# A change to a kernel

A Trainium2 kernel in raw Bass. Each change is traced through the code before it is run; then its result is given, and at the end why.

## The inputs

From the reference program:

~~~python
kernel_name = 'mk_conv_preact_d2_conv_nchw256_r4_c5e8cd'
~~~

The reference program's inputs, by name, type and shape:

~~~text
x: float32 [32, 64, 28, 28]
L0_conv_w1: float32 [256, 64, 3, 3]
L0_conv_bn1_scale: float32 [256]
L0_conv_bn1_bias: float32 [256]
L0_conv_bn1_mean: float32 [256]
L0_conv_bn1_var: float32 [256]
L0_conv_w2: float32 [256, 64, 3, 3]
L0_conv_bn2_scale: float32 [256]
L0_conv_bn2_bias: float32 [256]
L0_conv_bn2_mean: float32 [256]
L0_conv_bn2_var: float32 [256]
L0_conv_lambdas: float32 [4]
L1_conv_masks: float32 [8, 128, 128]
L1_conv_conv_w: float32 [1, 3, 7, 7]
L1_conv_in_gamma: float32 [64]
L1_conv_in_beta: float32 [64]
~~~

## The kernel

This version passes the check below. Parts that the changes do not touch are left out, as marked.

~~~python
from contextlib import ExitStack
import numpy as np
import concourse.bass as bass
from concourse import mybir
ALU = mybir.AluOpType
ACT = mybir.ActivationFunctionType
AX_X = mybir.AxisListType.X
F32 = mybir.dt.float32
BF16 = mybir.dt.bfloat16
F16 = mybir.dt.float16
P = 128
B, C, H, W = 32, 64, 28, 28
HW = H * W
HALF = HW // 2
RH = H // 2
TOP = RH + 1
NT = B // 2
G = 4
PW = W + 2
PAD = (H + 2) * PW
KS = 9
CH = 4
CP = CH * W
NJ = H // CH
MB, MH, MW = 8, 128, 128
KW = 7
NCH = 3
EPS = 1e-5
# ... lines 29 to 38 left out
K_RH = K_FIRST
K_ID = K_RH + H
# ... lines 41 to 43 left out
K_RW = K_SEL + 64
K_N = K_RW + CH * CP
Q_SCALE, Q_BIAS, Q_MEAN, Q_VAR, Q_LAM, Q_GAMMA, Q_BETA, Q_N = 0, 4, 8, 12, 16, 18, 19, 20
CLEARED = 5
BIG = 1024
LOW = 512 - HALF
AT_GROUP = 496
AT_ATT = 392
def wait(eng, sem, count):
    if count > 0:
        eng.wait_ge(sem, count)
def has(t):
    return 0 <= t < NT
def build(nc, x, w1, w2, par, scale1, masks, band_w, cst, out):
    x_v = x.rearrange("(t i) c h w -> t (i c) (h w)", i=2)
    out_v = out.rearrange("(t i) c h w -> t (i c) (h w)", i=2)
# ... lines 60 to 63 left out
    with ctx:
        def sb(name, shape, dt):
            return ctx.enter_context(nc.sbuf_tensor(name, shape, dt))
        def sem(name):
            return ctx.enter_context(nc.semaphore(name))
        X = sb("X", [P, NT, HW], F32)
# ... lines 70 to 72 left out
        round1 = sb("round1", [P, HW], F32)
        first = sb("first", [P, 2, HW], F16)
        round2 = sb("round2", [P, 2, HW], F16)
        gate0 = sb("gate0", [P, 2, HW], F16)
        S2 = sb("S2", [P, 2, 2, PAD], F16)
        RD = sb("RD", [P, 2, 2, 2, HW], F16)
        acc0 = sb("acc0", [P, 2, HW], F32)
        mask_b = sb("mask_b", [P, 2, HW], F32)
        att_b = sb("att_b", [P, 2, HW], F32)
# ... lines 82 to 87 stand in the diff
        veps = sb("veps", [P, 2, NT], F32)
        nm1 = sb("nm1", [P, NT], F32)
        ve1 = sb("ve1", [P, NT], F32)
        r1 = sb("r1", [P, NT], F32)
        nmr1 = sb("nmr1", [P, NT], F32)
        dm2 = sb("dm2", [P, NT], F32)
        b1 = sb("b1", [P, NT], F32)
        nm2 = sb("nm2", [P, NT], F32)
        ve2 = sb("ve2", [P, NT], F32)
        r2 = sb("r2", [P, NT], F32)
        nmr2 = sb("nmr2", [P, NT], F32)
        ve3 = sb("ve3", [P, NT], F32)
        r3 = sb("r3", [P, NT], F32)
        nsc3 = sb("nsc3", [P, NT], F32)
        sc3 = sb("sc3", [P, NT], F32)
        bi3 = sb("bi3", [P, NT], F32)
# ... lines 104 to 108 left out
        cs = sb("cs", [P, K_N], F32)
# ... lines 110 to 125 left out
        part = sb("part", [P, 3, 2], BF16)
# ... lines 127 to 129 left out
        g5 = sb("g5", [P, 2], F32)
        ng5 = sb("ng5", [P, 1], F32)
        mhalf = sb("mhalf", [P, 8], F32)
# ... lines 133 to 150 left out
        big = [ctx.enter_context(nc.psum_tensor(f"big{i}", [P, BIG], F32)) for i in range(3)]
        small = [ctx.enter_context(nc.psum_tensor(f"small{i}", [P, 512], F32)) for i in range(2)]
        SLOT = {"c2_0": 0, "c1_1": 0, "c1_0": 1, "y": 1, "c2_1": 2, "join": 2}
        def sums(name, first_half=0, halves=2):
            at = LOW + HALF * first_half
            return big[SLOT[name]][:, at:at + halves * HALF]
        def c1(t, q):
            return "c2_1" if t == 0 and q == 1 else f"c1_{q}"
        def inside(padded, row=0, rows=H):
            at = padded[:, PW + 1 + row * PW:PW + 1 + (row + rows - 1) * PW + W]
            return bass.AP(at.tensor, at.offset, [list(at.ap[0]), [PW, rows], [1, W]])
        def group1_at(n):
            a, z = BATCHES[n]
            at = AT_GROUP if n < 3 else AT_GROUP - 16
# ... lines 165 to 170 stand in the diff
            sem(n) for n in ("w2_in", "par_in", "cst_in", "mask_in", "band_in"))
        cst_rest, row_in, half_ones = sem("cst_rest"), sem("row_in"), sem("half_ones")
        row_signed, row_spread, ones_ready = sem("row_signed"), sem("row_spread"), sem("ones_ready")
        top1, parted_top, gated_top = sem("top1"), sem("parted_top"), sem("gated_top")
        w1_signs, w1_ready, join_ready = sem("w1_signs"), sem("w1_ready"), sem("join_ready")
        scale_sign = sem("scale_sign")
        w2_signs, w2_sums, w2_flips, w2_ready, col_read = (
            sem(n) for n in ("w2_signs", "w2_sums", "w2_flips", "w2_ready", "col_read"))
        cleared, prep, prep_pow, bn1_ready = sem("cleared"), sem("prep"), sem("prep_pow"), sem("bn1_ready")
# ... lines 180 to 184 left out
        stats = [sem(f"stats{i}") for i in range(3)]
        local = [sem(f"local{i}") for i in range(3)]
        group1, group2 = sem("group1"), sem("group2")
        mean1, mean2 = sem("mean1"), sem("mean2")
        steps1, steps2 = sem("steps1"), sem("steps2")
        var1, var2 = sem("var1"), sem("var2")
        rstd1, rstd2, shift2 = sem("rstd1"), sem("rstd2"), sem("shift2")
        bias1, shift1, square1 = sem("bias1"), sem("shift1"), sem("square1")
# ... lines 193 to 195 left out
        conv2_done, rounded2, whole2, split = sem("conv2_done"), sem("rounded2"), sem("whole2"), sem("split")
        y_done, y_added, block_relu, x1_ready = (
            sem(n) for n in ("y_done", "y_added", "block_relu", "x1_ready"))
        mask_bc = [sem(f"mask_bc{i}") for i in range(2)]
        norm2, u_ready, turned, maxed, pooled, mask_col = (
            sem(n) for n in ("norm2", "u_ready", "turned", "maxed", "pooled", "mask_col"))
        att_done, sigm, att_stored = sem("att_done"), sem("sigm"), sem("att_stored")
        warm_ready, att_spread, picks_ready = sem("warm_ready"), sem("att_spread"), sem("picks_ready")
        att_bc = [sem(f"att_bc{i}") for i in range(2)]
        o_ready, o_last = sem("o_ready"), sem("o_last")
# ... lines 206 to 220 stand in the diff
            def load_x(t):
                if has(t):
                    sp.dma_start(X[:, t, :], x_v[t]).then_inc(x_in[t], 16)
            def load_mask(t):
                if not has(t):
                    return
                wait(sp, u_ready, t - 1)
                for i in range(2):
                    sp.dma_start(mask_b[64 * i:64 * i + 64, t % 2, :],
                                 m_dram[t * 2 + i].partition_broadcast(64)).then_inc(mask_bc[t % 2], 16)
            def store_attention(t):
                if has(t) and t % 2:
                    sp.wait_ge(sigm, t // 2 + 1)
                    sp.dma_start(a_group[t // 2], att_s[:, :]).then_inc(att_stored, 16)
            def load_attention(t):
                if not has(t):
                    return
                sp.wait_ge(att_stored, (t // 2 + 1) * 16)
                wait(sp, o_ready, t - 1)
                for i in range(2):
# ... lines 241 to 253 stand in the diff
                sp.dma_start(w1f[:, q, :], w1[q]).then_inc(w1_in[q], 16)
            sp.dma_start(w2f, w2).then_inc(w2_in, 16)
            load_x(1)
            sp.dma_start(cs[:, K_FIRST:K_N], cst[:, K_FIRST:K_N]).then_inc(cst_rest, 16)
            sp.dma_start(mfull, masks.rearrange("b h w -> h b w")).then_inc(mask_in, 16)
            load_x(2)
            load_x(3)
            sp.dma_start(band[:, :, :], band_w).then_inc(band_in, 16)
# ... lines 262 to 267 left out
            sp.wait_ge(mask_stored, 32)
# ... lines 269 to 273 left out
                    load_attention(k - 4)
                    load_attention(k - 3)
                store_out(k - 7)
# ... lines 277 to 285 stand in the diff
                flat = S2[:, :, :, :].rearrange("p a q n -> p (a q) n")
                inside = flat[:, :, 2 * PW - 1:2 * PW + 1]
                sides = bass.AP(inside.tensor, inside.offset, [list(inside.ap[0]), list(inside.ap[1]),
# ... lines 289 to 339 left out
            def power2(t):
                if not has(t):
                    return
                pool.wait_ge(var2, t + 1)
                pool.tensor_tensor(r2[:, t:t + 1], ve2[:, t:t + 1], mhalf[:, 0:1], ALU.pow).then_inc(rstd2, 1)
                pool.wait_ge(rstd2, t + 1)
                pool.tensor_tensor(nmr2[:, t:t + 1], nm2[:, t:t + 1], r2[:, t:t + 1], ALU.mult).then_inc(shift2, 1)
            def make_u(t):
                if has(t):
                    pool.wait_ge(norm2, t + 1)
                    pool.wait_ge(mask_bc[t % 2], (t // 2 + 1) * 32)
                    pool.tensor_tensor(o[:, t, :], o[:, t, :], mask_b[:, t % 2, :], ALU.mult).then_inc(u_ready, 1)
            def mask_column(t):
                if not has(t):
                    return
                if t == 0:
                    pool.wait_ge(mask_mix, 8)
                wait(pool, att_done, t // 2 - 1)
                pool.tensor_copy(red[:, t // 2 % 2, 2, 1:NJ + 1, 2 * (t % 2):2 * (t % 2) + 2].rearrange("p j b -> p b j"),
                                 mT[:, 2 * t:2 * t + 2, :]).then_inc(mask_col, 1)
            def attend(t):
                if has(t):
                    pool.wait_ge(u_ready, t + 1)
                    pool.wait_ge(att_bc[t % 2], (t // 2 + 1) * 32)
                    pool.tensor_tensor(o[:, t, :], o[:, t, :], att_b[:, t % 2, :], ALU.mult).then_inc(o_ready, 1)
            def add_x(t):
                if has(t):
                    pool.wait_ge(block_relu, t + 1)
                    pool.tensor_tensor(X[:, t, :], X[:, t, :], acc0[:, t % 2, :], ALU.add).then_inc(x1_ready, 1)
            def scale3(t):
                if not has(t):
                    return
                one = slice(t, t + 1)
                pool.wait_ge(local[2], t + 1)
                pool.tensor_scalar(ve3[:, one], mv[:, 2, t, 1:2], EPS, None, ALU.add).then_inc(var3, 1)
                pool.wait_ge(var3, t + 1)
                pool.tensor_tensor(r3[:, one], ve3[:, one], mhalf[:, 0:1], ALU.pow).then_inc(rstd3, 1)
                pool.wait_ge(rstd3, t + 1)
                pool.tensor_tensor(nsc3[:, one], r3[:, one], ng5[:, :], ALU.mult).then_inc(nscale3, 1)
                pool.wait_ge(nscale3, t + 1)
# ... lines 380 to 385 stand in the diff
                    pool.tensor_tensor(o[:, t, :], o[:, t, :], X[:, t, :], ALU.add).then_inc(fin_added, 1)
            pool.memset(mhalf[:, :], -0.5).then_inc(half_ready, 1)
            pool.memset(E[:, :, :], 0.0).then_inc(cleared, 1)
            pool.wait_ge(half_ready, 1)
            pool.wait_ge(prep, 1)
            pool.tensor_tensor(rs[:, :], pv[:, :], mhalf[:, 0:4], ALU.pow).then_inc(prep_pow, 1)
# ... lines 392 to 397 left out
            mix_weights()
            make_bias1(0)
            make_bias1(1)
# ... lines 401 to 407 stand in the diff
                last_sum(k - 7)
                power2(k - 1)
                mask_column(k - 1)
                if k in BATCH_STEP:
# ... lines 412 to 432 stand in the diff
                if not has(t):
                    return
                act.wait_ge(mean1, batch(t) + 1)
                wait(act, joined, t)
                act.activation(signs[:, :], X[:, t, :], ACT.Sign, bias=nm1[:, t:t + 1]).then_inc(signed, 1)
# ... lines 438 to 452 left out
            def round_sums1(t, q):
                act.wait_ge(conv1_done, t * 2 + q + 1)
                wait(act, whole1, t * 2 + q)
                act.activation(round1[:, :], sums(c1(t, q)), ACT.Copy, bias=ROUND, scale=1.0 / IMG)\
                   .then_inc(rounded1, 1)
                act.wait_ge(rounded1, t * 2 + q + 1)
                wait(act, parted1, t * 2 + q - 1)
                wait(act, gated0, t * 2 + q - 1)
                if t == 0:
                    act.activation(first[:, q, 0:TOP * W], round1[:, 0:TOP * W], ACT.Copy, bias=-ROUND)\
                       .then_inc(top1, 1)
                    act.activation(first[:, q, TOP * W:HW], round1[:, TOP * W:HW], ACT.Copy, bias=-ROUND)\
                       .then_inc(whole1, 1)
                    return
                act.activation(first[:, q, :], round1[:, :], ACT.Copy, bias=-ROUND).then_inc(whole1, 1)
            def round_sums2(t, hh):
                if not has(t):
                    return
                act.wait_ge(conv2_done, t * 2 + hh + 1)
                wait(act, whole2, t * 2 + hh - 1)
                wait(act, split, t * 2 + hh - 1)
                act.activation(round2[:, hh, :], sums(f"c2_{hh}"), ACT.Copy, bias=BASE - MID).then_inc(rounded2, 1)
            def move_back(t, hh):
                if not has(t):
                    return
                act.wait_ge(rounded2, t * 2 + hh + 1)
                wait(act, y_done, (t - 2) * 2 + hh + 1)
                act.activation(RD[:, t % 2, hh, 0, :], round2[:, hh, :], ACT.Copy, bias=-BASE).then_inc(whole2, 1)
            def relu_block(t):
                if has(t):
                    act.wait_ge(y_added, t + 1)
                    act.wait_ge(bias1, batch(t) + 1)
                    act.activation(acc0[:, t % 2, :], acc0[:, t % 2, :], ACT.Relu, bias=b1[:, t:t + 1])\
                       .then_inc(block_relu, 1)
            def normalise2(t):
                if has(t):
                    act.wait_ge(shift2, t + 1)
                    act.activation(o[:, t, :], X[:, t, :], ACT.Identity, bias=nmr2[:, t:t + 1],
                                   scale=r2[:, t:t + 1]).then_inc(norm2, 1)
            def sigmoid(t):
# ... lines 493 to 499 stand in the diff
                               .to_broadcast([4 * NJ, 4 * NJ, 64]), ACT.Copy).then_inc(picks_ready, 1)
            def last_relu(t):
                if has(t):
# ... lines 503 to 508 stand in the diff
                   .then_inc(w1_signs, 1)
            act.dma_start(prm[:, :], par).then_inc(par_in, 16)
            act.dma_start(scale_row[:, :], scale1.unsqueeze(0)).then_inc(row_in, 16)
            act.wait_ge(half_ready, 1)
            act.activation(idle[:, :], mhalf[:, 0:4], ACT.Sign)
# ... lines 514 to 516 left out
            act.activation(scale_s[:, :], small[0][:, 0:2 * P], ACT.Copy).then_inc(scale_sign, 1)
# ... lines 518 to 522 left out
            act.activation(w2s[:, :, :].rearrange("p s o -> p (s o)"), w2f, ACT.Sign).then_inc(w2_signs, 1)
            for q in range(2):
# ... lines 525 to 562 stand in the diff
                    dve.wait_ge(x_in[t], 16)
                    stats_of(t, 0, X[:, t, :])
            def stats_x1(t):
                if has(t):
                    dve.wait_ge(x1_ready, t + 1)
# ... lines 568 to 578 stand in the diff
                dve.tensor_scalar(veps[:, n, a:z], ps[:, 1, :], EPS, None, ALU.add).then_inc(chain, 1)
                dve.tensor_tensor(dm[:, n, a:z], mv[:, n, a:z, 0], ps[:, 0, :], ALU.subtract).then_inc(chain, 1)
                dve.wait_ge(chain, 2 * count)
                if z - a == 1:
                    dve.scalar_tensor_tensor(ve[:, a:z], dm[:, n, a:z], dm[:, n, a:z], veps[:, n, a:z],
                                             ALU.mult, ALU.add).then_inc(var, 1)
                    return
                dve.tensor_tensor(dm2[:, a:z], dm[:, n, a:z], dm[:, n, a:z], ALU.mult).then_inc(square1, 1)
                dve.wait_ge(square1, count - 2)
                dve.tensor_tensor(ve[:, a:z], dm2[:, a:z], veps[:, n, a:z], ALU.add).then_inc(var, 1)
# ... lines 589 to 593 left out
            def terms2(t):
                if has(t):
                    dve.wait_ge(group2, t + 1)
                    group_terms(1, t, t + 1, group2_at(), nm2, ve2, mean2, steps2, t + 1, var2)
            def gates(t, q):
                row = TOP if t == 0 else 0
                at = row * W
# ... lines 601 to 603 left out
                ps = sums(c1(t, q))[:, at:HW]
# ... lines 605 to 611 left out
            def gates_top(q):
# ... lines 613 to 615 left out
                ps = sums(c1(0, q))[:, 0:n]
# ... lines 617 to 621 left out
            def split_sums(t, hh):
                if has(t):
                    dve.wait_ge(rounded2, t * 2 + hh + 1)
                    wait(dve, y_done, (t - 2) * 2 + hh + 1)
                    dve.scalar_tensor_tensor(RD[:, t % 2, hh, 1, :], round2[:, hh, :], BASE, sums(f"c2_{hh}"),
                                             ALU.subtract, ALU.subtract).then_inc(split, 1)
            def finish_block(t):
                if has(t):
                    dve.wait_ge(y_done, 2 * t + 2)
                    dve.wait_ge(rstd1, batch(t) + 1)
# ... lines 632 to 663 stand in the diff
                ins.then_inc(prep, 1)
                dve.wait_ge(prep, n_prep[0])
            def scales():
                dve.wait_ge(prep_pow, 1)
                link(dve.tensor_tensor(inv[:, :], prm[:, Q_SCALE:Q_SCALE + 4], rs[:, :], ALU.mult))
                link(dve.tensor_tensor(mshift[:, :], prm[:, Q_MEAN:Q_MEAN + 4], inv[:, :], ALU.mult))
# ... lines 670 to 756 left out
            flip_columns()
            keep_beta()
# ... lines 759 to 765 stand in the diff
                    stats_x(3)
                stats_x1(k - 1)
                if k == 1:
                    keep_mask_rows()
                reduce_chunks(k - 2, 0)
# ... lines 771 to 774 left out
                split_sums(k, 1)
# ... lines 776 to 780 left out
                terms2(k - 1)
# ... lines 782 to 787 left out
                    mix_masks()
                reduce_chunks(k - 2, 1)
# ... lines 790 to 813 stand in the diff
                a, z = BATCHES[n]
                pe.wait_ge(local[0], z)
                wait(pe, var1, n)
                if n >= 3:
                    k = next(k for k in BATCH_STEP if BATCH_STEP[k] == n)
                    wait(pe, pooled, 3 * (k - 1) - 4)
                    pe.wait_ge(var2, k - 1)
                pe.matmul(group1_at(n), cs[:, K_PAIR:K_PAIR + P],
                          mv[:, 0, a:z, :].rearrange("p t m -> p (t m)"), start=True, stop=True).then_inc(group1, 1)
            def group_2(t):
                if not has(t):
                    return
                pe.wait_ge(local[1], t + 1)
                wait(pe, pooled, 3 * t - 4)
                pe.matmul(group2_at(), cs[:, K_PAIR:K_PAIR + P], mv[:, 1, t, :], start=True, stop=True)\
                  .then_inc(group2, 1)
            def join(t):
# ... lines 831 to 838 left out
                for hh in range(2):
                    dst = small[hh][:, 0:HALF] if t == 1 else sums("join", hh, 1)
                    mm = pe.matmul(dst, join_w[:, :], signs[:, HALF * hh:HALF * (hh + 1)],
                                   start=True, stop=True)
                mm.then_inc(joined, 1)
            def window(row0, dy, dx, src):
                at = (row0 + dy) * PW + dx
                return bass.AP(src.tensor, src.offset + at, [list(src.ap[0]), [PW, RH], [1, W]])
            def conv1(t, q):
                pe.wait_ge(packed, t + 1)
                if q == 0:
                    wait(pe, y_added, t - 1)
                    wait(pe, gated, 2 * t - 1)
                else:
                    wait(pe, split, 2 * t - 1)
                acc = big[SLOT[c1(t, q)]]
                for s in range(KS):
                    for hh in range(2):
                        mm = pe.matmul(acc[:, LOW + HALF * hh:LOW + HALF * (hh + 1)],
                                       w1t[64 * hh:64 * hh + 64, q, s, :],
                                       window(RH * hh, s // 3, s % 3, E[64 * hh:64 * hh + 64, t % 2, :]),
                                       start=(s == 0), stop=(s == KS - 1))
                mm.then_inc(conv1_done, 1)
            def conv2(t, hh):
# ... lines 863 to 871 left out
                for s in range(9):
                    if t == 0 and hh == 0 and s == 5:
                        pe.wait_ge(w2_ready, 2)
                    for r in range(2):
                        for q in range(2):
                            mm = pe.matmul(acc[64 * q:64 * q + 64, LOW + HALF * r:LOW + HALF * (r + 1)],
# ... lines 878 to 881 left out
            def mix(t, hh):
                if not has(t):
                    return
                pe.wait_ge(split, 2 * t + hh + 1)
                if has(t + 1):
                    pe.wait_ge(gated, 2 * t + 3)
                pe.wait_ge(whole2, 2 * t + hh + 1)
                if t == 0 and hh == 0:
                    pe.wait_ge(mix_ready, 12)
                at = LOW + HALF * hh
                for m in range(6):
                    r, n = m // 3, m % 3
                    for i in range(2):
                        mm = pe.matmul(big[SLOT["y"]][64 * i:64 * i + 64, at:at + HALF], wa[:, i, r, n, :],
                                       RD[:, t % 2, hh, i, HALF * r:HALF * (r + 1)],
                                       start=(m == 0), stop=(m == 5))
                mm.then_inc(y_done, 1)
# ... lines 899 to 919 stand in the diff
                    return
                pe.wait_ge(pooled, t * 3 + (4 if t < NT - 3 else 3))
                pe.wait_ge(var1, 3)
                pe.wait_ge(mask_col, t + 1)
                if t == 1:
# ... lines 925 to 931 stand in the diff
                mm.then_inc(att_done, 1)
            def keep_clock(n, bank):
# ... lines 934 to 951 stand in the diff
                for b in range(MB):
                    mm = pe.matmul(small[0][:, b * H:(b + 1) * H], mfull[:, b, :], cs[:, K_RH:K_RH + H],
                                   start=True, stop=True)
                mm.then_inc(mask_h, 1)
            def resize_mask_w():
                pe.wait_ge(mask_hs, 1)
                pe.wait_ge(cst_rest, 16)
                for k in range(CH):
                    mm = pe.matmul(small[0][0:CP, 0:MB * NJ], cs[:, K_RW + CP * k:K_RW + CP * (k + 1)],
                                   mh[:, :, k:H:CH], start=(k == 0), stop=(k == CH - 1))
                mm.then_inc(mask_hw, 1)
            def turn_mask():
                pe.wait_ge(mask_mix, 8)
                pe.wait_ge(mask_hs, 1)
                for g in range(2):
                    mm = pe.matmul(small[0][0:CP, CP * g:CP * (g + 1)],
# ... lines 968 to 970 left out
            def sum_weights(across):
                pe.wait_ge(w2_signs, 1)
                pe.wait_ge(half_ones, 4)
                for s in range(9):
                    if across:
                        mm = pe.matmul(big[0][:, 0:2], w2s[:, s, :], half_w[:, 0:P:64],
                                       start=(s == 0), stop=(s == 8))
                    else:
                        mm = pe.matmul(small[0][:, 0:P], half_w[:, :], w2s[:, s, :],
# ... lines 980 to 1000 left out
            keep_clock(6, big[0])
            pe.wait_ge(w1_ready, 1)
            conv1(0, 0)
            pe.wait_ge(w1_ready, 2)
            conv1(0, 1)
            group_1(1)
            sum_weights(False)
            sum_weights(True)
            fold_beta()
# ... lines 1010 to 1019 stand in the diff
                if k == 1:
                    turn_mask()
                turn(k - 2, 0)
                conv2(k, 1)
                if k == 1:
                    pe.wait_ge(mask_rows, 2)
# ... lines 1026 to 1033 stand in the diff
                for hh in range(2):
                    mix(k, hh)
# ... lines 1036 to 1054 stand in the diff
    inv = f(1.0) / f(n_out / n_in)
    kernel = max(inv, f(1.0))
    at = (np.arange(n_out, dtype=f) + f(0.5)) * inv - f(0.5)
    w = np.maximum(f(0), f(1) - np.abs(at[None, :] - np.arange(n_in, dtype=f)[:, None]) / kernel)
    return (w / w.sum(axis=0, keepdims=True)).astype(f)
def constants():
    cst = np.zeros((P, K_N), np.float32)
    cst[:, K_ID:K_ID + P] = np.eye(P)
# ... lines 1063 to 1083 left out
    for at, one, two in ((Q_SCALE, L0_conv_bn1_scale, L0_conv_bn2_scale), (Q_BIAS, L0_conv_bn1_bias, L0_conv_bn2_bias),
                         (Q_MEAN, L0_conv_bn1_mean, L0_conv_bn2_mean), (Q_VAR, L0_conv_bn1_var, L0_conv_bn2_var)):
# ... lines 1086 to 1113 left out
~~~

## The check

Each version is built for the chip and then run in the instruction-level simulator with its race detector on. The run must end, and the outputs must be finite and agree with the reference within bounds. A version can fail by a data race, a semaphore race, a deadlock, NaN or inf, wrong values, a read of memory that it has not written, or a refusal by the build. The simulator fills memory that was never written with NaN and refuses most reads of bytes that still belong to an earlier tile. The race detector takes semaphore waits and drains, with what follows from them, as order. Queue order serves between TensorE's matmuls and transposes, except in the row-tile case below; on another engine it does not order a compute instruction's write after an earlier compute instruction's read, whatever the distance. It also counts as data races, when nothing orders them, two engines on one PSUM bank and 32-partition quadrant, reads included; two matmuls from different row tiles of one tiling mode into one bank and quadrant; and two Pool instructions in which different Q7 cores both read or both write the same 16 partitions, the cores being counted from each operand's start partition. A wait on an engine's compute instruction covers its earlier compute instructions. Most reads of SBUF or PSUM bytes last written under another tensor's name are refused, padding included.

## Change 1, to the kernel above

~~~diff
--- before.py
+++ after.py
@@ -82,6 +82,10 @@
         picks = sb("picks", [4 * NJ, 4 * NJ, 64], F32)
         red = sb("red", [CP, 2, NCH, NJ + 2, 4], F32)
         att_s = sb("att_s", [4 * NJ, CP], F32)
+        turn_w = sb("turn_w", [P, P + 2], F32)
+        r2_sq = sb("r2_sq", [P, 1], F32)
+        r2_g5 = sb("r2_g5", [P, 1], F32)
+        r2_ng5 = sb("r2_ng5", [P, 1], F32)
         bnst = sb("bnst", [P, 3, NT, 2, 6], F32)
         mv = sb("mv", [P, 3, NT, 2], F32)
         dm = sb("dm", [P, 2, NT], F32)
@@ -165,6 +169,8 @@
             return small[1 if n < 3 else 0][:, at:at + 2 * (z - a)]
         def group2_at():
             return small[0][:, AT_GROUP:AT_GROUP + 2]
+        def att_at(t):
+            return (big[0][:, 0:CP] if t == 13 else small[1][:, AT_ATT:AT_ATT + CP])[0:4 * NJ, :]
         x_in = [sem(f"x_in{t}") for t in range(NT)]
         w1_in = [sem(f"w1_in{q}") for q in range(2)]
         w2_in, par_in, cst_in, mask_in, band_in = (
@@ -206,15 +212,33 @@
         var3, rstd3, nscale3, scale3_ready = sem("var3"), sem("rstd3"), sem("nscale3"), sem("scale3_ready")
         fin_relu, fin_added, fin_last = sem("fin_relu"), sem("fin_added"), sem("fin_last")
         stored = sem("stored")
+        halves_added, halves_relu, halves_ready, u_parts = (
+            sem(n) for n in ("halves_added", "halves_relu", "halves_ready", "u_parts"))
+        turn_ready, last_scales, late_var, late_pow, o_halves, last_relus, last_sums = (
+            sem(n) for n in ("turn_ready", "last_scales", "late_var", "late_pow", "o_halves", "last_relus", "last_sums"))
+        scaled_late = {t: sem(f"scaled_late{t}") for t in range(9, NT)}
         BATCHES = [(0, 1), (1, 2), (2, 4), (4, 6), (6, 9), (9, 12), (12, 16)]
         BATCH_STEP = {2: 3, 4: 4, 7: 5, 10: 6}
         X_END = {1: (4, 5), 2: (6,), 3: (7, 8), 4: (10,), 5: (11,), 7: (13,), 9: (15,)}
         X_MID = {4: (9,), 6: (12,), 8: (14,)}
         def batch(t):
             return next(n for n, (a, z) in enumerate(BATCHES) if a <= t < z)
-        POOL_MASKS = NT - 1
-        POOL_ATTENDS = NT - 2
-        POOL_SUMS = NT - 3
+        LAST = NT - 1
+        LATE = NT - 7
+        STATS_ORDER = list(range(NT - 4)) + [15, 12, 14, 13]
+        LATE_POWS = [(9, 10), (10, 12), (15, 16), (12, 13), (14, 15), (13, 14)]
+        VECTOR_SUMS = [15, 12, 13]
+        def nth_stats(t):
+            return STATS_ORDER.index(t)
+        def nth_pow(t):
+            return next(n for n, (a, z) in enumerate(LATE_POWS) if a <= t < z)
+        LAST_BANKS = {14: (small[1], big[0][:, 512:BIG], small[0]),
+                      15: (big[2][:, 0:512], big[2][:, 512:BIG], big[0][:, 0:512])}
+        SPREAD = {14: big[0], 15: big[2]}
+        def turned_at(t, n):
+            return LAST_BANKS[t][n] if t in LAST_BANKS else small[1 - n % 2]
+        def half(m):
+            return slice(HALF * m, HALF * (m + 1))
         block = ctx.enter_context(nc.Block())
         @block.sync
         def _(sp):
@@ -241,13 +265,12 @@
                     sp.dma_start(att_b[64 * i:64 * i + 64, t % 2, :],
                                  a_dram[t * 2 + i].partition_broadcast(64)).then_inc(att_bc[t % 2], 16)
             def store_out(t):
-                if not has(t):
-                    return
-                if t < POOL_SUMS:
+                if has(t):
                     sp.wait_ge(fin_added, t + 1)
-                else:
-                    sp.wait_ge(fin_last, t - POOL_SUMS + 1)
-                sp.dma_start(out_v[t], o[:, t, :]).then_inc(stored, 16)
+                    sp.dma_start(out_v[t], o[:, t, :]).then_inc(stored, 16)
+            def store_last(n, t, part=slice(0, HW)):
+                sp.wait_ge(last_sums, n)
+                sp.dma_start(out_v[t][:, part], o[:, t, part]).then_inc(stored, 16)
             load_x(0)
             sp.dma_start(cs[:, 0:K_FIRST], cst[:, 0:K_FIRST]).then_inc(cst_in, 16)
             for q in range(2):
@@ -277,9 +300,15 @@
             store_attention(13)
             load_attention(12)
             load_attention(13)
-            for t in range(NT - 7, NT):
+            for t in (9, 10, 11):
                 store_out(t)
-            sp.wait_ge(stored, NT * 16)
+            store_last(1, 15, half(0))
+            store_last(2, 15, half(1))
+            store_last(3, 12)
+            sp.wait_ge(fin_added, 13)
+            sp.dma_start(out_v[14], o[:, 14, :]).then_inc(stored, 16)
+            store_last(4, 13)
+            sp.wait_ge(stored, (NT + 1) * 16)
         @block.gpsimd
         def _(pool):
             def clear_borders():
@@ -380,6 +409,20 @@
                 pool.tensor_scalar(bi3[:, one], mv[:, 2, t, 0:1], nsc3[:, one], g5[:, 1:2], ALU.mult, ALU.add)\
                     .then_inc(scale3_ready, 1)
                 pool.tensor_scalar(sc3[:, one], nsc3[:, one], -1.0, None, ALU.mult).then_inc(scale3_ready, 1)
+            def late_power(t):
+                n = nth_pow(t)
+                a, z = LATE_POWS[n]
+                pool.wait_ge(late_var, n + 1)
+                pool.tensor_tensor(r3[:, a:z], ve3[:, a:z], mhalf[:, 0:z - a], ALU.pow).then_inc(late_pow, 1)
+            def last_pair_scales():
+                pool.wait_ge(rstd2, NT)
+                one = r2[:, LAST:NT]
+                pool.tensor_tensor(r2_sq[:, :], one, one, ALU.mult).then_inc(last_scales, 1)
+                pool.tensor_tensor(r2_g5[:, :], one, g5[:, 0:1], ALU.mult).then_inc(last_scales, 1)
+                pool.tensor_tensor(r2_ng5[:, :], one, ng5[:, :], ALU.mult).then_inc(last_scales, 1)
+            def sum_14():
+                pool.wait_ge(last_relus, 4)
+                pool.tensor_tensor(o[:, 14, :], o[:, 14, :], X[:, 14, :], ALU.add).then_inc(fin_added, 1)
             def last_sum(t):
                 if has(t):
                     pool.wait_ge(fin_relu, t + 1)
@@ -401,7 +444,7 @@
             power1(2)
             make_bias1(2)
             pool.wait_ge(cleared, CLEARED)
-            for k in range(1, NT):
+            for k in range(1, NT - 1):
                 add_x(k - 1)
                 attend(k - 5)
                 scale3(k - 6)
@@ -412,21 +455,28 @@
                     power1(BATCH_STEP[k])
                     make_bias1(BATCH_STEP[k])
                 make_u(k - 1)
+            add_x(14)
+            attend(10)
+            last_sum(8)
+            power2(14)
+            late_power(9)
+            mask_column(14)
+            mask_column(15)
+            make_u(14)
             attend(11)
-            scale3(10)
+            power2(15)
+            last_pair_scales()
             last_sum(9)
-            power2(15)
-            mask_column(15)
             attend(12)
-            scale3(11)
+            late_power(10)
+            attend(13)
+            late_power(15)
             last_sum(10)
-            attend(13)
-            scale3(12)
+            late_power(12)
             last_sum(11)
-            scale3(13)
-            last_sum(12)
-            scale3(14)
-            scale3(15)
+            late_power(14)
+            late_power(13)
+            sum_14()
         @block.scalar
         def _(act):
             def sign_x(t):
@@ -493,7 +543,7 @@
                 if has(t) and t % 2:
                     act.wait_ge(att_done, t // 2 + 1)
                     wait(act, att_stored, t // 2 * 16)
-                    act.activation(att_s[:, :], small[1][0:4 * NJ, AT_ATT:AT_ATT + CP], ACT.Sigmoid).then_inc(sigm, 1)
+                    act.activation(att_s[:, :], att_at(t), ACT.Sigmoid).then_inc(sigm, 1)
             def repeat_picks():
                 act.wait_ge(cst_rest, 16)
                 act.activation(picks[:, :, :], cs[0:4 * NJ, K_ID:K_ID + 4 * NJ].unsqueeze(2)
@@ -503,6 +553,33 @@
                     act.wait_ge(scale3_ready, 2 * t + 2)
                     act.activation(o[:, t, :], o[:, t, :], ACT.Relu, bias=bi3[:, t:t + 1],
                                    scale=sc3[:, t:t + 1]).then_inc(fin_relu, 1)
+            def relu_halves(m):
+                act.wait_ge(halves_added, m + 1)
+                act.wait_ge(bias1, batch(LAST) + 1)
+                ps = sums("y", m, 1)
+                act.activation(ps, ps, ACT.Relu, bias=b1[:, LAST:NT]).then_inc(halves_relu, 1)
+            def make_turn_w():
+                act.wait_ge(rstd2, NT)
+                act.activation(turn_w[:, :], cs[:, K_ID:K_ID + P + 2], ACT.Copy, scale=r2[:, LAST:NT])\
+                   .then_inc(turn_ready, 1)
+            def scale_late(t):
+                one = slice(t, t + 1)
+                plus, minus = (r2_g5, r2_ng5) if t == LAST else (g5, ng5)
+                if t == LAST:
+                    act.wait_ge(last_scales, 3)
+                act.wait_ge(late_pow, nth_pow(t) + 1)
+                act.wait_ge(local[2], nth_stats(t) + 1)
+                act.activation(nsc3[:, one], r3[:, one], ACT.Copy, scale=minus[:, 0:1]).then_inc(scaled_late[t], 1)
+                act.activation(sc3[:, one], r3[:, one], ACT.Copy, scale=plus[:, 0:1]).then_inc(scaled_late[t], 1)
+                act.wait_ge(scaled_late[t], 1)
+                act.activation(bi3[:, one], mv[:, 2, t, 0:1], ACT.Identity, bias=g5[:, 1:2], scale=nsc3[:, one])\
+                   .then_inc(scaled_late[t], 1)
+                act.wait_ge(scaled_late[t], 3)
+            def late_relu(t, part=slice(0, HW), scale=True):
+                if scale:
+                    scale_late(t)
+                act.activation(o[:, t, part], o[:, t, part], ACT.Relu, bias=bi3[:, t:t + 1], scale=sc3[:, t:t + 1])\
+                   .then_inc(fin_relu if t < NT - 4 else last_relus, 1)
             def sign_w1(q):
                 act.wait_ge(w1_in[q], 16)
                 act.activation(w1s[:, q, :, :].rearrange("p s o -> p (s o)"), w1f[:, q, :], ACT.Sign)\
@@ -525,38 +602,48 @@
                 round_sums1(0, q)
             sign_x(1)
             pack_signs(1)
-            for k in range(NT):
+            for k in range(NT - 1):
                 round_sums2(k, 0)
                 move_back(k, 0)
-                if has(k + 1):
-                    round_sums1(k + 1, 0)
+                round_sums1(k + 1, 0)
                 last_relu(k - 7)
                 round_sums2(k, 1)
                 move_back(k, 1)
-                if has(k + 1):
-                    round_sums1(k + 1, 1)
+                round_sums1(k + 1, 1)
+                if k == 3:
+                    repeat_picks()
                 sigmoid(k - 3)
                 sign_x(k + 2)
                 normalise2(k - 1)
                 pack_signs(k + 2)
                 relu_block(k)
-            last_relu(9)
+            round_sums2(15, 0)
+            move_back(15, 0)
+            last_relu(8)
+            round_sums2(15, 1)
+            move_back(15, 1)
+            relu_halves(0)
+            normalise2(14)
+            relu_halves(1)
+            late_relu(9)
             sigmoid(13)
-            last_relu(10)
-            repeat_picks()
-            normalise2(15)
-            last_relu(11)
-            last_relu(12)
+            make_turn_w()
             sigmoid(15)
-            last_relu(13)
-            last_relu(14)
-            last_relu(15)
+            late_relu(10)
+            late_relu(11)
+            for m in range(2):
+                late_relu(15, half(m), m == 0)
+            late_relu(12)
+            late_relu(14)
+            late_relu(13)
         @block.vector
         def _(dve):
             def stats_of(t, n, src):
                 for i in range(2):
                     dve.bn_stats(bnst[:, n, t, i, :], src[:, HALF * i:HALF * (i + 1)]).then_inc(stats[n], 1)
-                dve.wait_ge(stats[n], 2 * t + 2)
+                add_up(t, n)
+            def add_up(t, n):
+                dve.wait_ge(stats[n], 2 * (nth_stats(t) if n == 2 else t) + 2)
                 dve.bn_aggr(mv[:, n, t, :], bnst[:, n, t, :, :]).then_inc(local[n], 1)
             def stats_x(t):
                 if has(t):
@@ -568,11 +655,18 @@
                     stats_of(t, 1, X[:, t, :])
             def stats_o(t):
                 if has(t):
-                    if t < POOL_ATTENDS:
-                        dve.wait_ge(o_ready, t + 1)
-                    else:
-                        dve.wait_ge(o_last, t - POOL_ATTENDS + 1)
+                    dve.wait_ge(o_ready, t + 1)
                     stats_of(t, 2, o[:, t, :])
+            def late_eps(t):
+                a, z = LATE_POWS[nth_pow(t)]
+                if t < z - 1:
+                    return
+                dve.wait_ge(local[2], nth_stats(t) + 1)
+                if t == LAST:
+                    dve.wait_ge(last_scales, 1)
+                    dve.tensor_scalar(ve3[:, a:z], mv[:, 2, t, 1:2], r2_sq[:, :], EPS, ALU.mult, ALU.add).then_inc(late_var, 1)
+                else:
+                    dve.tensor_scalar(ve3[:, a:z], mv[:, 2, a:z, 1], EPS, None, ALU.add).then_inc(late_var, 1)
             def group_terms(n, a, z, sums_at, nm, ve, mean, chain, count, var):
                 ps = sums_at.rearrange("p (t m) -> p m t", m=2)
                 dve.tensor_scalar(nm[:, a:z], ps[:, 0, :], -1.0, None, ALU.mult).then_inc(mean, 1)
@@ -632,32 +726,48 @@
                     wait(dve, x1_ready, t - 1)
                     dve.scalar_tensor_tensor(acc0[:, t % 2, :], X[:, t, :], r1[:, t:t + 1], sums("y"),
                                              ALU.mult, ALU.add).then_inc(y_added, 1)
-            def add_x(t):
-                dve.wait_ge(block_relu, t + 1)
-                dve.wait_ge(x1_ready, t)
-                dve.tensor_tensor(X[:, t, :], X[:, t, :], acc0[:, t % 2, :], ALU.add).then_inc(x1_ready, 1)
-            def make_u(t):
-                dve.wait_ge(norm2, t + 1)
-                dve.wait_ge(mask_bc[t % 2], (t // 2 + 1) * 32)
-                dve.wait_ge(u_ready, t)
-                dve.tensor_tensor(o[:, t, :], o[:, t, :], mask_b[:, t % 2, :], ALU.mult).then_inc(u_ready, 1)
+            def finish_half(m):
+                ps = sums("y", m, 1)
+                dve.wait_ge(y_done, 2 * LAST + m + 1)
+                dve.wait_ge(rstd1, batch(LAST) + 1)
+                dve.scalar_tensor_tensor(ps, X[:, LAST, half(m)], r1[:, LAST:NT], ps, ALU.mult, ALU.add)\
+                   .then_inc(halves_added, 1)
+            def add_half(m):
+                ps = sums("y", m, 1)
+                dve.wait_ge(halves_relu, m + 1)
+                dve.tensor_tensor(ps, ps, X[:, LAST, half(m)], ALU.add).then_inc(halves_ready, 1)
+                dve.wait_ge(halves_ready, m + 1)
+                dve.bn_stats(bnst[:, 1, LAST, m, :], ps).then_inc(stats[1], 1)
+            def make_u_part(n):
+                a, z = ((0, 3 * CP), (3 * CP, HW))[n]
+                dve.wait_ge(mean2, NT)
+                dve.wait_ge(mask_bc[LAST % 2], (LAST // 2 + 1) * 32)
+                dve.scalar_tensor_tensor(o[:, LAST, a:z], sums("y")[:, a:z], nm2[:, LAST:NT], mask_b[:, LAST % 2, a:z],
+                                         ALU.add, ALU.mult).then_inc(u_parts, 1)
             def reduce_chunks(t, n):
                 if not has(t):
                     return
                 dve.wait_ge(turned, t * 3 + n + 1)
                 wait(dve, att_done, t // 2 - 1)
                 j0, nj = 3 * n, min(3, NJ - 3 * n)
-                ps = small[1 - n % 2][0:CP, 0:nj * (P + 2)].rearrange("p (j m) -> p j m", m=P + 2)
+                ps = turned_at(t, n)[0:CP, 0:nj * (P + 2)].rearrange("p (j m) -> p j m", m=P + 2)
                 dst = [red[:, t // 2 % 2, c, 1 + j0:1 + j0 + nj, 2 * (t % 2):2 * (t % 2) + 2] for c in range(2)]
                 dve.tensor_reduce(dst[1], ps[:, :, 0:P].rearrange("p j (i c) -> p j i c", i=2), AX_X, ALU.max)\
                    .then_inc(maxed, 1)
                 dve.tensor_copy(dst[0], ps[:, :, P:P + 2]).then_inc(pooled, 1)
             def attend_last(t):
-                dve.wait_ge(att_spread, t - POOL_ATTENDS + 1)
-                dve.tensor_tensor(o[:, t, :], o[:, t, :], big[t % 2][:, LOW:LOW + HW], ALU.mult).then_inc(o_last, 1)
-            def last_sum(t):
-                dve.wait_ge(fin_relu, t + 1)
-                dve.tensor_tensor(o[:, t, :], o[:, t, :], X[:, t, :], ALU.add).then_inc(fin_last, 1)
+                n = {15: 0, 14: 1}[t]
+                for m in range(2):
+                    ps = SPREAD[t][:, LOW + HALF * m:LOW + HALF * (m + 1)]
+                    dve.wait_ge(att_spread, 2 * n + m + 1)
+                    dve.tensor_tensor(o[:, t, half(m)], o[:, t, half(m)], ps, ALU.mult).then_inc(o_halves, 1)
+                    dve.wait_ge(o_halves, 2 * n + m + 1)
+                    dve.bn_stats(bnst[:, 2, t, m, :], o[:, t, half(m)]).then_inc(stats[2], 1)
+                add_up(t, 2)
+            def late_sum(t, part=slice(0, HW), n=0):
+                dve.wait_ge(last_relus, n)
+                src = sums("y")[:, part] if t == LAST else X[:, t, part]
+                dve.tensor_tensor(o[:, t, part], o[:, t, part], src, ALU.add).then_inc(last_sums, 1)
             n_prep = [0]
             def link(ins):
                 n_prep[0] += 1
@@ -759,7 +869,7 @@
             for q in range(2):
                 gates(0, q)
             stats_x(2)
-            for k in range(NT):
+            for k in range(NT - 1):
                 stats_o(k - 6)
                 split_sums(k, 0)
                 if k == 0:
@@ -790,24 +900,41 @@
                 reduce_chunks(k - 2, 2)
                 for t in X_END.get(k, ()):
                     stats_x(t)
+            stats_o(9)
+            late_eps(9)
+            split_sums(15, 0)
+            stats_x1(14)
+            reduce_chunks(13, 0)
+            split_sums(15, 1)
+            terms2(14)
+            finish_half(0)
+            reduce_chunks(13, 1)
+            reduce_chunks(13, 2)
+            finish_half(1)
+            for m in range(2):
+                add_half(m)
+            add_up(LAST, 1)
             stats_o(10)
-            add_x(15)
-            stats_x1(15)
-            reduce_chunks(14, 0)
             terms2(15)
+            for n in range(2):
+                make_u_part(n)
+            for t in (14, 15):
+                for n in range(3):
+                    reduce_chunks(t, n)
             stats_o(11)
-            reduce_chunks(14, 1)
-            reduce_chunks(14, 2)
-            make_u(15)
+            late_eps(11)
+            attend_last(15)
+            late_eps(15)
             stats_o(12)
-            for n in range(3):
-                reduce_chunks(15, n)
+            late_eps(12)
+            attend_last(14)
+            late_eps(14)
+            late_sum(15, half(0), 1)
+            late_sum(15, half(1), 2)
             stats_o(13)
-            for t in range(POOL_ATTENDS, NT):
-                attend_last(t)
-                stats_o(t)
-            for t in range(POOL_SUMS, NT):
-                last_sum(t)
+            late_eps(13)
+            late_sum(12, n=3)
+            late_sum(13, n=5)
         @block.tensor
         def _(pe):
             def group_1(n):
@@ -899,21 +1026,32 @@
             def turn(t, n):
                 if not has(t):
                     return
-                if n == 0:
+                if t == LAST:
+                    pe.wait_ge(u_parts, min(n, 1) + 1)
+                    if n == 0:
+                        pe.wait_ge(turn_ready, 1)
+                        pe.wait_ge(split, 2 * NT)
+                    elif n == 2:
+                        wait(pe, sigm, 7)
+                elif t == LAST - 1:
+                    if n == 0:
+                        pe.wait_ge(u_ready, t + 1)
+                        pe.wait_ge(pooled, t * 3)
+                    elif n == 2:
+                        pe.wait_ge(var2, NT)
+                elif n == 0:
                     pe.wait_ge(u_ready, t + 1)
                     wait(pe, var1, 3)
                     wait(pe, pooled, t * 3)
-                    if t == NT - 2:
-                        pe.wait_ge(sigm, t // 2)
                 elif n == 1:
-                    wait(pe, var2, t + 1 if t == 14 else min(t + 2, NT))
+                    wait(pe, var2, t + 2)
                 else:
                     pe.wait_ge(pooled, t * 3 + 1)
                     wait(pe, sigm, t // 2)
                 for j in range(3 * n, min(3 * n + 3, NJ)):
                     at = (j - 3 * n) * (P + 2)
-                    mm = pe.matmul(small[1 - n % 2][0:CP, at:at + P + 2], o[:, t, CP * j:CP * (j + 1)],
-                                   cs[:, K_ID:K_ID + P + 2], start=True, stop=True)
+                    mm = pe.matmul(turned_at(t, n)[0:CP, at:at + P + 2], o[:, t, CP * j:CP * (j + 1)],
+                                   turn_w[:, :] if t == LAST else cs[:, K_ID:K_ID + P + 2], start=True, stop=True)
                 mm.then_inc(turned, 1)
             def attention(t):
                 if not has(t) or t % 2 == 0:
@@ -925,7 +1063,7 @@
                     pe.wait_ge(band_in, 16)
                 for m in range(9):
                     c, dj = m // 3, m % 3
-                    mm = pe.matmul(small[1][0:4 * NJ, AT_ATT:AT_ATT + CP],
+                    mm = pe.matmul(att_at(t),
                                    red[:, t // 2 % 2, c, dj:dj + NJ, :].rearrange("p j b -> p (j b)"),
                                    band[:, m * CH:(m + 1) * CH, :].rearrange("p k w -> p (k w)"),
                                    start=(m == 0), stop=(m == 8))
@@ -934,18 +1072,17 @@
                 for _ in range(n):
                     pe.matmul(bank[:, LOW:512], warm[:, 0:P], warm[:, :], start=True, stop=True)
             def spread_attention(t):
-                if t == POOL_ATTENDS:
+                if t == LAST:
                     pe.wait_ge(picks_ready, 1)
                     pe.wait_ge(sigm, NT // 2)
-                    pe.wait_ge(y_added, NT)
-                for at in range(0, HW, CP):
-                    row = at // CP * 4 + 2 * (t % 2)
-                    for a, b in ((at, min(at + CP, HALF)), (max(at, HALF), at + CP)):
-                        if a < b:
-                            mm = pe.matmul(big[t % 2][:, LOW + a:LOW + b],
-                                           picks[:, row:row + 2, :].rearrange("p r c -> p (r c)"),
-                                           att_s[:, a - at:b - at], start=True, stop=True)
-                mm.then_inc(att_spread, 1)
+                for m in range(2):
+                    lo, hi = HALF * m, HALF * (m + 1)
+                    for j in range(lo // CP, (hi - 1) // CP + 1):
+                        row = 4 * j + 2 * (t % 2)
+                        a, b = max(lo, CP * j), min(hi, CP * (j + 1))
+                        mm = pe.matmul(SPREAD[t][:, LOW + a:LOW + b], picks[:, row:row + 2, :].rearrange("p r c -> p (r c)"),
+                                       att_s[:, a - CP * j:b - CP * j], start=True, stop=True)
+                    mm.then_inc(att_spread, 1)
             def resize_mask():
                 pe.wait_ge(mask_in, 16)
                 pe.wait_ge(packed, 2)
@@ -1010,10 +1147,9 @@
             keep_clock(6, big[0][:, 512:BIG])
             join(1)
             keep_clock(3, big[0][:, 512:BIG])
-            for k in range(NT):
+            for k in range(NT - 1):
                 conv2(k, 0)
-                if has(k + 1):
-                    conv1(k + 1, 0)
+                conv1(k + 1, 0)
                 if k == 0:
                     resize_mask()
                     group_1(2)
@@ -1026,8 +1162,7 @@
                 if k in BATCH_STEP:
                     group_1(BATCH_STEP[k])
                 group_2(k - 1)
-                if has(k + 1):
-                    conv1(k + 1, 1)
+                conv1(k + 1, 1)
                 if k == 0:
                     resize_mask_w()
                 attention(k - 3)
@@ -1036,19 +1171,24 @@
                 turn(k - 2, 1)
                 turn(k - 2, 2)
                 join(k + 2)
+            conv2(15, 0)
+            turn(13, 0)
+            conv2(15, 1)
+            mix(15, 0)
+            group_2(14)
+            turn(13, 1)
+            turn(13, 2)
+            mix(15, 1)
+            keep_clock(3, big[0][:, 0:512])
             attention(13)
+            keep_clock(4, big[0][:, 512:BIG])
+            group_2(15)
             for n in range(3):
                 turn(14, n)
-            pe.wait_ge(split, 2 * NT)
-            keep_clock(8, big[2])
-            group_2(15)
-            keep_clock(10, big[2])
             for n in range(3):
                 turn(15, n)
-            keep_clock(3, big[2])
             attention(15)
-            keep_clock(2, big[2])
-            for t in range(POOL_ATTENDS, NT):
+            for t in (15, 14):
                 spread_attention(t)
 def resize_weights(n_in, n_out):
     f = np.float32
~~~

### Trace

1. Hunks in order.
   - New SBUF: `turn_w`, `r2_sq`, `r2_g5`, `r2_ng5`. `att_at(13)` is big[0] columns 0:112.
   - New semaphores; tables `STATS_ORDER`, `LATE_POWS`, `LAST_BANKS`, `SPREAD`.
   - SP: stores 9 to 11, 15 in halves, 12, 14, 13; final count (NT+1)*16.
   - Pool: loop ends at k=14; tail with `late_power`, `last_pair_scales`, `sum_14`.
   - ACT: `relu_halves`, `make_turn_w`, `scale_late`, `late_relu`; `repeat_picks` moves to k=3.
   - DVE: block 15 finished in place in big[1], `make_u_part`, `late_eps`, half-wise `attend_last`, `late_sum`.
   - PE: new `turn` banks and waits, half-wise spread, new tail.

2. Is block 15's algebra intact? `make_u_part` stores (x1 + nm2)*mask without r2. `turn_w` is the identity block scaled by r2 per partition, and that partition is the contraction dim, so both the channel max and the appended columns see r2*u. Later var(o)*r2_sq + EPS, `sc3 = r3*r2*g5` and `nsc3 = r3*(r2*ng5)` restore the scale, and bi3 = mean*nsc3 + `g5[:, 1:2]`. The values match.

3. Are the out-of-order counters right? DVE does third statistics as 0..11, 15, 12, 14, 13, which is STATS_ORDER; `local[2]` for 15 is 13, 12 is 14, 14 is 15, 13 is 16. `late_eps` runs 9, 11, 15, 12, 14, 13, so late_var is 1..6, and Pool powers come as 9, 10, 15, 12, 14, 13 with n = 0..5. ACT's last_relus: 15a=1, 15b=2, 12=3, 14=4, 13=5; readers use 1, 2, 3, 4 (`sum_14`) and 5. last_sums 1..4 fit `store_last`. fin_added: 0..11 gives 12, `sum_14` gives 13. Stores: 12+2+1+1+1 = 17 = NT+1. Each of these compute semaphores has one incrementing engine, so a count names one instruction.

4. Big[1] in the tail. Half 0 is columns 120:512 (bank 0), half 1 is 512:904 (bank 1). May PE overwrite y(14) early? `mix(15,0)` waits split 31, a DVE instruction queued behind block 14's finish, so y(14) has been read. While PE does `mix(15,1)` in bank 1, DVE `finish_half(0)` is in bank 0. ACT `relu_halves(0)` waits halves_added 1; DVE next touches bank 0 in `add_half(0)`, after halves_relu 1. ACT half 1 overlaps only DVE bank 0. `add_half(1)` waits halves_relu 2, and its halves_ready 2 wait orders `make_u_part`, which spans both banks (336:784). Same-engine reads of nm2 wait mean2 16. The Trainium skill's PSUM page has such conflicts counted by bank and quadrant; none forms.

5. Big[0]. `keep_clock(3, big[0][:, 0:512])` writes 120:512 after `mix(15,1)`, so split and whole2 have passed 31 and both readers of c2_0 are done. `attention(13)` writes 0:112, same bank, PE order, K=112 against 128 rows. Clocking then moves to bank 1 while ACT `sigmoid(13)` reads bank 0. `turn(14,1)` uses bank 1, read only by DVE. `turn(15,2)` goes to bank 0: it waits sigm 7, which is exactly `sigmoid(13)`.

6. small[0] and small[1]. `group_2(14)` waits pooled 38 (chunk (12,1) read). `turn(13,1)` waits var2 15, after `terms2(14)`. `group_2(15)` waits pooled 41, chunk (13,1). `turn(14,2)` into small[0] waits var2 16. `turn(14,0)` into small[1] waits pooled 42; the ACT read of attention 11 there is covered by the sigm 6 wait in `turn(13,2)`. `attention(15)` waits pooled 48, so chunk (14,0) is read.

7. Big[2]. `turn(15,0)` waits split 32, and `mix(15,1)` had waited whole2 32, so ACT and DVE have left c2_1. Spread(15) and spread(14) follow attention(15)'s pooled 48, which frees big[2] and big[0]. Segments for m=0: j=0..3, ending 336:392, i.e. column 512; m=1 starts at a=392, j=3, and ends at 784. Every matmul stays in one bank. DVE reads half m after att_spread 2n+m+1, while PE is in the other bank.

8. Same-engine hazards. ACT: nsc3 waits scaled_late 1, then 3 before the relu; half two of 15 reuses it. DVE: o_halves precede each bn_stats, stats[2] waits 2*nth+2. Pool: rstd2 16 precedes `last_pair_scales`. `att_s` is overwritten by `sigmoid(15)` after att_stored 112. `red` slot 1 for 14 waits att_done 6, the attention(11) reader. mask_b slot 1 is read after mask_bc 256.

9. Does removal of DVE `add_x(15)`, `make_u(15)` leave a waiter? x1_ready is asked up to 15, by `stats_x1(14)`. u_ready is asked up to 15 by `turn(14,0)`; block 15 uses u_parts. norm2 reaches 15, read by `make_u(14)`. o_ready reaches 14 and is asked 14. No waiter is stranded.

10. Deadlock walk. PE `mix(15,0)` needs split 31 and whole2 31: DVE and ACT reach these early. `group_2(14)` needs stats_x1(14), from Pool add_x(14), from relu_block(14). ACT relu_halves(0), then normalise2(14) needs power2(14), from terms2(14), which precedes finish_half(0) on DVE and needs only group_2(14). ACT relu_halves(1) needs finish_half(1) and mix(15,1). DVE add_half, stats_o(10) needs attend(10), whose attention load comes from sigmoid(11). terms2(15) needs group_2(15), past attention(13). Pool power2(15) follows attend(11). ACT make_turn_w comes after sigmoid(13), both satisfiable. DVE reduces 14 and 15, then stats_o(11), attend_last(15): sigmoid(15) needs only store 13. Pool attend(12) and attend(13) precede late_power(15), fed by sigm 7 through SP. late_relu(10), (11), (15), (12), (14), (13) follow late_pow 2, 2, 3, 4, 5, 6. Acyclic. SP's middle loop is left out; its order is unchanged, and Pool keeps the old order around attend(10), last_sum(8), make_u(14).

11. Operand legality. No DVE instruction takes two PSUM tensor inputs: `finish_half` has X and ps, `add_half` ps and X, `make_u_part` ps and mask_b. PSUM writes are fp32. Pool touches only SBUF. ACT Copy with a pointer scale and immediate bias is an ordinary scale operand. The new SBUF tensors hold 532 bytes per partition; the total cannot be formed, with several buffers left out. Eighteen semaphores are added.

12. First reads of new names: turn_w after turn_ready, r2_sq after last_scales 1, r2_g5 and r2_ng5 after last_scales 3, picks after picks_ready. g5/ng5 on ACT: ordered through late_pow, since Pool already used them in scale3.

13. Weighing. No fault was found. The riskiest new access is `turn(15,2)` writing big[0] bank 0, where `sigmoid(13)` reads; `wait(pe, sigm, 7)` closes it. The in-place work in big[1] is closed by halves_added, halves_relu and halves_ready. The forecast is a pass, with residual risk in left-out lines.

Verdict before the run: it passes the check (chance of passing: 85 in 100).

### Result

The version passed the check.

## Why change 1 passed

A near version failed with a data race:

~~~text
PsumBankConflict: PSUM bank conflict (core 0): PE WRITE(small1) and the earlier Activation READ(small1) both use PSUM bank 7, partitions 0-31, and nothing orders them: the earlier instruction is Activation instruction #224 and engine PE is only synchronized with Activation instructions through #219.
Prior Instruction I-1340 : ACT Activation wait:S[att_stored]>=96 out=[dt.float32@att_s_set:[[112, 28], [1, 112]]] in=[dt.float32@small1_set+392:[[512, 28], [1, 112]], 0, 1, 0] func=ActivationFunctionType.Sigmoid  update:S[sigm]++1
[cut]
~~~

From that version to this one:

~~~diff
--- before.py
+++ after.py
@@ -170,4 +170,6 @@
         def group2_at():
             return small[0][:, AT_GROUP:AT_GROUP + 2]
+        def att_at(t):
+            return (big[0][:, 0:CP] if t == 13 else small[1][:, AT_ATT:AT_ATT + CP])[0:4 * NJ, :]
         x_in = [sem(f"x_in{t}") for t in range(NT)]
         w1_in = [sem(f"w1_in{q}") for q in range(2)]
@@ -542,5 +544,5 @@
                     act.wait_ge(att_done, t // 2 + 1)
                     wait(act, att_stored, t // 2 * 16)
-                    act.activation(att_s[:, :], small[1][0:4 * NJ, AT_ATT:AT_ATT + CP], ACT.Sigmoid).then_inc(sigm, 1)
+                    act.activation(att_s[:, :], att_at(t), ACT.Sigmoid).then_inc(sigm, 1)
             def repeat_picks():
                 act.wait_ge(cst_rest, 16)
@@ -1056,5 +1058,4 @@
                     return
                 pe.wait_ge(pooled, t * 3 + (4 if t < NT - 3 else 3))
-                wait(pe, sigm, t // 2)
                 pe.wait_ge(var1, 3)
                 pe.wait_ge(mask_col, t + 1)
@@ -1063,5 +1064,5 @@
                 for m in range(9):
                     c, dj = m // 3, m % 3
-                    mm = pe.matmul(small[1][0:4 * NJ, AT_ATT:AT_ATT + CP],
+                    mm = pe.matmul(att_at(t),
                                    red[:, t // 2 % 2, c, dj:dj + NJ, :].rearrange("p j b -> p (j b)"),
                                    band[:, m * CH:(m + 1) * CH, :].rearrange("p k w -> p (k w)"),
@@ -1181,5 +1182,5 @@
             keep_clock(3, big[0][:, 0:512])
             attention(13)
-            keep_clock(4, big[0][:, 0:512])
+            keep_clock(4, big[0][:, 512:BIG])
             group_2(15)
             for n in range(3):
~~~

The risk is the bank that `sigmoid(13)` reads while PE moves on to block 14. The near version's message shows an Activation Sigmoid with `wait:S[att_stored]>=96`. Since 96 = 6·16, that is `sigmoid(13)`, reading small1 from column 392.

PE's unordered write to small1 is likely `turn(14, 0)`, the next PE write there after `attention(13)`. Its waits, `u_ready` 15 and `pooled` 42, say nothing about `sigm` 7. The near version's `wait(pe, sigm, t // 2)` asked only 6 in `attention(13)`; it asked 7 in `attention(15)`, after the turns.

Here `att_at(13)` puts both the matmul and the Sigmoid in `big[0][:, 0:CP]`, bank 0 of big[0]. `keep_clock(4, big[0][:, 512:BIG])` and `turn(14, 1)` use its other bank. The first later PE write to bank 0 is `turn(15, 2)`, behind `wait(pe, sigm, 7)`. `attention(15)` still writes small[1], but the last Sigmoid to read it before that write is `sigmoid(11)`, covered by `sigm` 6 in `turn(13, 2)`, so its own wait could go.

The rule is the check's and the PSUM page's: two engines on one bank and quadrant need an order, reads included.

On a chip. No chip run of this version is shown, and a pass in the simulator leaves that open.

The trace in hindsight. The forecast was right. Step 5 decided it: it followed bank 0 of big[0] from `attention(13)` to `turn(15,2)` and closed it with `sigm` 7. Step 6 supplied the other half, `sigm` 6 for small[1].

Step 10 is false in "sigmoid(15) needs only store 13": the code also has `act.wait_ge(att_done, t // 2 + 1)`, so att_done 8. The walk survives, since `attention(15)` precedes the spread on PE.

Steps 4 and 10 lean on left-out lines: the calls that finish block 14 on DVE and SP's middle loop. Step 11 could form no SBUF total. The pass settles that the kernel builds, that this run ends, and that its values agree.

To carry over. When a PSUM result gets a later reader on another engine, find the next PE write to that bank and check that PE's waits up to it cover that reader, by that reader's semaphore at that reader's own count or by what follows from other waits; if not, add the wait, or check what a move to another bank does to every later user of both banks.
